# A change to a kernel

A Trainium2 kernel in raw Bass. Each change is traced through the code before it is run; then its result is given, and at the end why.

## The inputs

From the reference program:

~~~python
kernel_name = 'mk_gnn_preln_d1_gnn_r16_14283c'
_drawn_inputs = setup_inputs
def setup_inputs(seed: int=0):
    np.random.seed(seed)
    _w = jnp.asarray
    def _rec_inputs():
        import jax
        import jax.numpy as jnp
        _gk = jax.random.key(seed)
        x = -0.000202 + 1 * jax.random.normal(jax.random.fold_in(_gk, 1), (6250, 128), jnp.float32)
        src = jax.random.randint(jax.random.fold_in(_gk, 2), (200000,), 0, 6250, jnp.int32)
        dst = jnp.minimum((6250 * jax.random.uniform(jax.random.fold_in(_gk, 3), (200000,)) ** 2.0).astype(jnp.int32), 99999)
        _o = jnp.argsort(dst, stable=True)
        src = src[_o]
        dst = dst[_o]
        return (x, src, dst)
    x, src, dst = _rec_inputs()
    def _L0_gnn_setup():
        import jax, jax.numpy as jnp
        import numpy as np
        N = 3125
        E = 50000
        DIN = 128
        H = 256
        DOUT = 128
        NEG_SLOPE = 0.01
        def _lin(key, din, dout):
            return jax.random.normal(key, (din, dout), jnp.float32) * (1.0 / np.sqrt(din))
        def _sage_conv(x, src, dst, Wl, bl, Wr):
            agg = jax.ops.segment_max(x[src], dst, num_segments=x.shape[0])
            agg = jnp.where(jnp.isfinite(agg), agg, 0.0)
            return agg @ Wl + bl + x @ Wr
        key = jax.random.key(seed)
        ks = jax.random.split(key, 10)
        return {'x': jax.random.normal(ks[0], (N, DIN), jnp.float32), 'edge_index': jax.random.randint(ks[1], (2, E), 0, N, dtype=jnp.int64), 'Wl1': _lin(ks[2], DIN, H), 'bl1': jnp.zeros((H,), jnp.float32), 'Wr1': _lin(ks[3], DIN, H), 'Wl2': _lin(ks[4], H, H), 'bl2': jnp.zeros((H,), jnp.float32), 'Wr2': _lin(ks[5], H, H), 'Wl3': _lin(ks[6], H, DOUT), 'bl3': jnp.zeros((DOUT,), jnp.float32), 'Wr3': _lin(ks[7], H, DOUT)}
    _L0_gnn_all = _L0_gnn_setup()
    _L0_gnn_in = {k: v for k, v in _L0_gnn_all.items() if k in ('Wl1', 'bl1', 'Wr1', 'Wl2', 'bl2', 'Wr2', 'Wl3', 'bl3', 'Wr3')}
    del _L0_gnn_all
    return {'x': x, 'src': src, 'dst': dst, 'L0_gnn_Wl1': _L0_gnn_in['Wl1'], 'L0_gnn_bl1': _L0_gnn_in['bl1'], 'L0_gnn_Wr1': _L0_gnn_in['Wr1'], 'L0_gnn_Wl2': _L0_gnn_in['Wl2'], 'L0_gnn_bl2': _L0_gnn_in['bl2'], 'L0_gnn_Wr2': _L0_gnn_in['Wr2'], 'L0_gnn_Wl3': _L0_gnn_in['Wl3'], 'L0_gnn_bl3': _L0_gnn_in['bl3'], 'L0_gnn_Wr3': _L0_gnn_in['Wr3']}
def setup_inputs(seed=0):
    import zlib
    import numpy as np
    out = dict(_drawn_inputs(seed))
    spreads = {'L0_gnn_bl1': (0.0, 0.27), 'L0_gnn_bl2': (0.0, 0.1), 'L0_gnn_bl3': (0.0, 0.285)}
    factors = {}
    for name, (base, spread) in spreads.items():
        noise = np.random.default_rng([zlib.crc32(name.encode()), seed]).standard_normal(out[name].shape)
        drawn = base * np.exp(spread * noise) if base else spread * noise
        out[name] = jnp.asarray(drawn.astype(out[name].dtype))
    for name, factor in factors.items():
        out[name] = (out[name] * factor).astype(out[name].dtype)
    return out
~~~

## The kernel

This version passes the check below. Parts that the changes do not touch are left out, as marked.

~~~python
from contextlib import ExitStack
import concourse.bass as bass
from concourse import mybir
ALU = mybir.AluOpType
ACT = mybir.ActivationFunctionType
AXIS = mybir.AxisListType
F32 = mybir.dt.float32
BF16 = mybir.dt.bfloat16
I32 = mybir.dt.int32
U32 = mybir.dt.uint32
P = 128
LANE_BITS = 7
BLOCKS = 9
# ... lines 14 to 24 stand in the diff
TOP_EXPONENT = 0x7F000000
SLOPE = 0.01
EPS = 1e-5
NO_NODE = 1 << 20
def gnn_program(nc, x, src, dst, weights, out):
    NODES, F_IN = x.shape
    COLS = src.shape[1]
    TILES = NODES // P
    STEPS = -(-COLS // RING_COLS)
    LAST = COLS - (STEPS - 1) * RING_COLS
    TAIL_STEPS = TILES // TAIL_TILES
    PAIRS = TILES // 2
    assert TILES % TAIL_TILES == 0
    assert PAIRS < STEPS
    shapes = [wl.shape for wl, _, _ in weights]
# ... lines 40 to 52 stand in the diff
    widths = sorted({s[0] for s in shapes})
    logs = {w: nc.dram_tensor(f"running_max_log_{w}", (LOG_ROWS, w), F32).ap() for w in widths}
    with ExitStack() as ctx:
        def sb(name, shape, dt=F32):
            return ctx.enter_context(nc.sbuf_tensor(name, shape, dt))
        def ps(name, shape, dt=F32):
            return ctx.enter_context(nc.psum_tensor(name, shape, dt))
        def sem(name):
            return ctx.enter_context(nc.semaphore(name))
        ring = sb("ring", [P, RING_COLS * F_MAX])
# ... lines 63 to 65 left out
        HOT = P + TILES
        HOT_WORDS = RING_COLS * HOT // 2
        assert second >= TILES * F_IN and second + max(TILES * F_IN, HOT_WORDS) <= RING_COLS * F_MAX
        hot = ring[:, second:second + HOT_WORDS].bitcast(BF16).rearrange("p (c h) -> p c h", h=HOT)
        own = sb("own", [P, TILES * F_MAX])
        src_t = sb("src_t", [P, STEPS * RING_COLS], I32)
        dst_t = sb("dst_t", [P, COLS], I32)
        restart = sb("restart", [P, COLS])
# ... lines 74 to 81 stand in the diff
            wr_sb.append(sb(f"wr{l}", [P, k // P, n]))
# ... lines 83 to 89 stand in the diff
        upper = sb("upper", [P, P])
        ones = sb("ones", [P, P])
        prev_last = sb("prev_last", [P, 1], I32)
        cols = sb("cols", [P, 8])
        patch_row = sb("patch_row", [P, 1], I32)
# ... lines 95 to 105 left out
        zeros = sb("zeros", [P, 2 * F_MAX])
        empty_row = sb("empty_row", [1, F_MAX])
        no_hot = sb("no_hot", [P, HOT], BF16)
        upto = sb("upto", [P, TILES])
        ends = sb("ends", [P, TILES])
        zero_tiles = sb("zero_tiles", [P, TILES])
        h_in = [sb(f"h_in{b}", [P, F_MAX]) for b in range(2)]
        h_turned = [sb(f"h_turned{b}", [P, KC_MAX, P]) for b in range(2)]
# ... lines 114 to 129 stand in the diff
        stats_done, var_done, std_done, norm_ready = (
            sem("stats_done"), sem("var_done"), sem("std_done"), sem("norm_ready"))
        h0_scaled, h0_rest_done = sem("h0_scaled"), sem("h0_rest_done")
        h0_done, h0_stored, empty_stored = sem("h0_done"), sem("h0_stored"), sem("empty_stored")
        join_diag, join_spread = sem("join_diag"), sem("join_spread")
        index_staged, gathers_open = sem("index_staged"), sem("gathers_open")
# ... lines 136 to 141 stand in the diff
        in_turned, in_copied, own_mm, own_done = (
            sem("in_turned"), sem("in_copied"), sem("own_mm"), sem("own_done"))
# ... lines 144 to 157 stand in the diff
        next_row = nc.dram_tensor("sort_next_row", (SLOTS, 1), F32).ap()
        sorted_src = nc.dram_tensor("sorted_src", (P * COLS, 1), I32).ap()
        sorted_dst = nc.dram_tensor("sorted_dst", (P * COLS, 1), I32).ap()
        assert 2 * SLOTS <= RING_COLS * F_MAX
        bin_counts, bin_starts = ring[0:1, 0:SLOTS], ring[0:1, SLOTS:2 * SLOTS]
# ... lines 163 to 166 left out
        order_checked, order_summed, unsorted_known = (
            sem("order_checked"), sem("order_summed"), sem("unsorted_known"))
        sort_loaded = [sem(f"sort_loaded_{what}") for what in ("dst_row", "dst", "src")]
        sort_put = [sem(f"sort_put_{what}") for what in ("next_row", "src", "dst")]
        sort_free, sort_keyed, sort_fetched = sem("sort_free"), sem("sort_keyed"), sem("sort_fetched")
        sort_placed, sort_v, sort_open = sem("sort_placed"), sem("sort_v"), sem("sort_open")
        assert 2 * COLS * DMA < 1 << 16
# ... lines 174 to 184 stand in the diff
            return body[:, bass.ds((step * BLOCKS + b) * (BLOCK_COLS * w), columns * w)]
        block = ctx.enter_context(nc.Block())
        @block.gpsimd
        def _(pool):
            pool.iota(lane_i[:, :], [[1, P]], base=0, channel_multiplier=0).then_inc(iota_done, 1)
            pool.iota(part_i[:, 0:1], [[0, 1]], base=0, channel_multiplier=1).then_inc(iota_done, 1)
            pool.iota(part_i[:, 1:2], [[0, 1]], base=0, channel_multiplier=COLS).then_inc(iota_done, 1)
# ... lines 192 to 219 left out
            with pool.If(pool.value_load(unsorted[0:1, 0:1], min_val=0, max_val=1 << 24)):
# ... lines 221 to 239 left out
                with nc.allow_non_contiguous_dma(reason="one word of each partition's run of edges"):
                    pool.dma_start(prev_last[1:P, :], in_runs[0:P - 1, COLS - 1:COLS]).then_inc(sort_done, DMA)
                pool.wait_ge(sort_done, 6 * DMA)
            for l, (w, _n) in enumerate(shapes):
# ... lines 244 to 251 stand in the diff
                        if not first:
                            pool.wait_ge(logged[b], i * DMA + LOGGED[b] * l)
                        pool.sem_inc(gathers_open, 1)
                        for u in range(width(b, last)):
                            c = b * BLOCK_COLS + u
# ... lines 257 to 274 left out
                pool.indirect_dma_start(
                    logs[w], bass.IndirectOffsetOnAxis(ap=patch_row[:, 0:1].bitcast(U32), axis=0),
                    patch[:, 0:w], None,
# ... lines 278 to 294 stand in the diff
            dve.memset(eps[:, :], EPS).then_inc(const_done, 1)
            dve.memset(zero_tiles[:, :], 0.0).then_inc(const_done, 1)
            if COLS < STEPS * RING_COLS:
# ... lines 298 to 315 stand in the diff
                dve.wait_ge(x_loaded[s], DMA)
                if s:
                    dve.wait_ge(var_done, TAIL_TILES * s)
                for k in range(TAIL_TILES):
                    dve.bn_stats(stats[:, k, :], x_all[:, s * TAIL_TILES + k, :]).then_inc(stats_done, 1)
                dve.wait_ge(stats_done, TAIL_TILES * (s + 1))
                for k in range(TAIL_TILES):
                    dve.bn_aggr(mean_var[:, s * TAIL_TILES + k, :], stats[:, k, :]).then_inc(var_done, 1)
# ... lines 324 to 403 left out
            def stage_first_step():
                for b in range(BLOCKS):
                    dve.tensor_copy(index_stage[:, b, :], src_t[:, b * BLOCK_COLS:(b + 1) * BLOCK_COLS]
                                    ).then_inc(index_staged, 1)
# ... lines 408 to 431 left out
            dve.tensor_scalar(restart[:, 1:COLS], restart[:, 1:COLS], LOWEST, None, ALU.mult).then_inc(prep_done, 1)
            dve.memset(restart[:, 0:1], LOWEST).then_inc(prep_done, 1)
            dve.tensor_scalar(diag[:, 0, :], ident[:, :], cols[:, 2:3], None, ALU.mult).then_inc(join_diag, 1)
            dve.tensor_scalar(diag[:, 1, :], ident[:, :], cols[:, 3:4], None, ALU.mult).then_inc(join_diag, 1)
            dve.wait_ge(join_spread, 1)
            dve.tensor_scalar(join_row[:, :, :].rearrange("p a b -> p (a b)"), carry_ps[:, 0:2 * P],
# ... lines 438 to 477 stand in the diff
                if l == 0:
                    dve.wait_ge(count_ready, 1)
                    dve.tensor_copy(count[:, :], hist_ps[:, 0:TILES]).then_inc(ends_step, 1)
                    dve.wait_ge(count_spread, 1)
                    dve.tensor_copy(total[:, :], hist_ps[:, TILES:2 * TILES]).then_inc(ends_step, 1)
                    dve.wait_ge(ends_step, 2)
                    dve.tensor_tensor_scan(upto[:, :], total[:, :], zero_tiles[:, :], 0.0,
                                           ALU.add, ALU.add).then_inc(ends_step, 1)
# ... lines 486 to 499 left out
                for c in range(kc):
                    dve.tensor_tensor_scan(carry_scan[:, c, :], join_row[:, 1, :],
                                           carry_ps[:, c * P:(c + 1) * P], 0.0,
                                           ALU.add, ALU.max).then_inc(join_step, 1)
                for c in range(kc):
                    before = sum(s[0] for s in shapes[:l]) // P
                    dve.wait_ge(join_step, before + c + 1)
                    dve.tensor_tensor(incoming[:, c, 1:P], carry_scan[:, c, 0:P - 1],
                                      join_row[:, 0, 1:P], ALU.add).then_inc(incoming_ready, 1)
# ... lines 509 to 587 stand in the diff
            for f in range(2):
                mm = pe.matmul(carry_ps[:, f * P:(f + 1) * P], ones[:, :], diag[:, f, :],
                               start=True, stop=True)
            mm.then_inc(join_spread, 1)
# ... lines 592 to 629 stand in the diff
                    pe.matmul(hist_ps[:, 0:TILES], upper[:, :], count[:, :], start=True, stop=True)
                    pe.matmul(hist_ps[:, TILES:2 * TILES], ones[:, :], count[:, :],
                              start=True, stop=True).then_inc(count_spread, 1)
# ... lines 633 to 682 stand in the diff
                if s < TAIL_STEPS - 1:
                    deviation(s + 1)
                act.wait_ge(norm_ready, 2 * (s + 1))
                for k in range(s * TAIL_TILES, s * TAIL_TILES + ACT_TILES):
                    nc.scalar.activation(h0_all[:, k, :], x_all[:, k, :], ACT.Relu, bias=shift[:, k:k + 1],
                                         scale=rstd[:, k:k + 1]).then_inc(h0_done, 1)
            for b in range(3):
                nc.scalar.activation(agg[b][:, :], zeros[:, :], ACT.Copy).then_inc(agg_zeroed, 1)
            for l, (w, n) in enumerate(shapes):
# ... lines 692 to 724 stand in the diff
            h0_rows = tables[0].rearrange("(t p) f -> p t f", p=P)
            for s in range(TAIL_STEPS):
                t = slice(s * TAIL_TILES, (s + 1) * TAIL_TILES)
                sp.dma_start(x_all[:, t, :], x_rows[:, t, :]).then_inc(x_loaded[s], DMA)
                if s == 0:
                    sp.dma_start(dst_t[:, :], dst).then_inc(edges_loaded, DMA)
                    with nc.allow_non_contiguous_dma(reason="one word of each partition's run of edges"):
                        sp.dma_start(prev_last[1:P, :], dst[0:P - 1, COLS - 1:COLS]).then_inc(edges_loaded, DMA)
# ... lines 733 to 738 left out
            for w in widths:
                sp.dma_start(logs[w][P * COLS:LOG_ROWS, :], empty_row[:, 0:w]).then_inc(empty_stored, DMA)
            for s in range(TAIL_STEPS):
                t = slice(s * TAIL_TILES, (s + 1) * TAIL_TILES)
                sp.wait_ge(h0_done, ACT_TILES * (s + 1))
                sp.wait_ge(h0_rest_done, s + 1)
                sp.dma_start(h0_rows[:, t, :], h0_all[:, t, :]).then_inc(h0_stored, DMA)
            for l, (w, n) in enumerate(shapes):
# ... lines 747 to 768 stand in the diff
    from concourse.bass_utils import run_bass_kernel_spmd
    x = np.ascontiguousarray(inputs["x"])
    nodes, features = x.shape
    edges = inputs["src"].shape[0]
    group = P * TAIL_TILES
    rows = -(-nodes // group) * group
# ... lines 775 to 790 left out
    given = {
        name: nc.dram_tensor(name, a.shape, mybir.dt.from_np(a.dtype), kind="ExternalInput").ap()
# ... lines 793 to 799 left out
~~~

## The check

Each version is built for the chip and then run in the instruction-level simulator with its race detector on. The run must end, and the outputs must be finite and agree with the reference within bounds. A version can fail by a data race, a semaphore race, a deadlock, NaN or inf, wrong values, a read of memory that it has not written, or a refusal by the build. The simulator fills memory that was never written with NaN and refuses most reads of bytes that still belong to an earlier tile.

## Change 1, to the kernel above

~~~diff
--- before.py
+++ after.py
@@ -14,11 +14,11 @@
 BLOCK_COLS = 6
 RING_COLS = BLOCKS * BLOCK_COLS
 TAIL_TILES = 10
-TAIL_PAIRS = TAIL_TILES // 2
-SHARES = (0, 4, TAIL_TILES)
-BUFFERS = (0, 1, 0, 1, 2)
-REUSE = tuple(next(d for d in range(1, TAIL_PAIRS + 1) if BUFFERS[q - d] == BUFFERS[q])
-              for q in range(TAIL_PAIRS))
+STORES = 5
+BANKS = 3
+STEP_PAIRS = RING_COLS // 2
+BLOCK_PAIRS = BLOCK_COLS // 2
+PRIMED = BANKS
 ACT_TILES = 8
 DMA = 16
 LOWEST = -3.4028234663852886e38
@@ -40,13 +40,18 @@
     F_MAX = max(max(s) for s in shapes)
     KC_MAX = F_MAX // P
     LOG_ROWS = P * COLS + 1
-    SCANS_STEP = RING_COLS + 1
-    SCANS = (STEPS - 1) * SCANS_STEP + LAST + 1
+    SCANS = COLS + 1
+    LAST_PAIRS = -(-LAST // 2)
+    LIFTS = (STEPS - 1) * STEP_PAIRS + LAST_PAIRS
     STAGED = STEPS * BLOCKS
+    assert STEP_PAIRS % BANKS == 0 and BLOCK_COLS % 2 == 0
+    assert TILES % 2 == 0 and PAIRS % STORES == 0 and TILES < LAST
     def width(b, last):
         return max(0, min(BLOCK_COLS, LAST - b * BLOCK_COLS)) if last else BLOCK_COLS
     def used_blocks(last):
         return [b for b in range(BLOCKS) if width(b, last)]
+    def pairs_before(b, last):
+        return min(b * BLOCK_PAIRS, LAST_PAIRS) if last else b * BLOCK_PAIRS
     LANDED = [DMA * ((STEPS - 1) * BLOCK_COLS + width(b, True)) for b in range(BLOCKS)]
     LOGGED = [DMA * (STEPS - 1 + (width(b, True) > 0)) for b in range(BLOCKS)]
     tables = [nc.dram_tensor(f"features_{l}", (NODES, s[0]), F32).ap() for l, s in enumerate(shapes)]
@@ -74,8 +79,7 @@
         dst_lane = sb("dst_lane", [P, COLS], BF16)
         dst_tile = sb("dst_tile", [P, COLS], BF16)
         index_stage = sb("index_stage", [P, BLOCKS, BLOCK_COLS], I32)
-        end_row = sb("end_row", [P, TILES + TAIL_TILES], I32)
-        end_stage = [sb(f"end_stage{h}", [P, SHARES[h + 1] - SHARES[h]], I32) for h in range(2)]
+        end_row = sb("end_row", [P, TILES], I32)
         wl_sb, wr_sb, b_sb = [], [], []
         for l, (k, n) in enumerate(shapes):
             wl_sb.append(sb(f"wl{l}", [P, k // P, n]))
@@ -83,7 +87,6 @@
             b_sb.append(sb(f"b{l}", [1, n]))
         lane_i = sb("lane_i", [P, P], I32)
         lane = sb("lane", [P, P])
-        lane_bf = sb("lane_bf", [P, P], BF16)
         part_i = sb("part_i", [P, 2], I32)
         part = sb("part", [P, 2])
         ident = sb("ident", [P, P])
@@ -114,16 +117,17 @@
         agg = [sb(f"agg{b}", [P, 2 * F_MAX]) for b in range(3)]
         finite = [sb(f"finite{b}", [P, 2 * F_MAX], I32) for b in range(3)]
         z_sum = [sb(f"z_sum{b}", [P, 2 * F_MAX]) for b in range(3)]
-        h_out = [sb(f"h_out{k}", [P, 2 * F_MAX]) for k in range(TAIL_PAIRS)]
-        carry = sb("carry", [P, F_MAX])
+        h_out = [sb(f"h_out{k}", [P, 2 * F_MAX]) for k in range(STORES)]
         carry_scan = sb("carry_scan", [P, KC_MAX, P])
         incoming = sb("incoming", [P, KC_MAX, P])
         patch = sb("patch", [P, F_MAX])
         turn_ps = [ps(f"turn_ps{b}", [P, 512]) for b in range(3)]
         mm_ps = [ps(f"mm_ps{b}", [P, 512]) for b in range(3)]
-        hist_ps = mm_ps[2]
+        hist_ps = turn_ps[2]
         carry_ps = ps("carry_ps", [P, 512])
         back_ps = ps("back_ps", [P, 512])
+        scan_ps = [mm_ps[2], carry_ps, back_ps]
+        lane_ps = mm_ps[2][:, 256:256 + P]
         x_loaded = [sem(f"x_loaded{s}") for s in range(TAIL_STEPS)]
         edges_loaded, weights_loaded = sem("edges_loaded"), sem("weights_loaded")
         iota_done, const_done, prep_done = sem("iota_done"), sem("const_done"), sem("prep_done")
@@ -136,6 +140,7 @@
         landed = [sem(f"landed{b}") for b in range(BLOCKS)]
         scan_done = sem("scan_done")
         logged = [sem(f"logged{b}") for b in range(BLOCKS)]
+        lifted = sem("lifted")
         hot_ready, hot_used = sem("hot_ready"), [sem(f"hot_used{b}") for b in range(BLOCKS)]
         count_ready, count_spread, ends_step = sem("count_ready"), sem("count_spread"), sem("ends_step")
         in_loaded = [sem(f"in_loaded{b}") for b in range(2)]
@@ -144,14 +149,14 @@
         carry_turned, join_step, incoming_ready, incoming_turned = (
             sem("carry_turned"), sem("join_step"), sem("incoming_ready"), sem("incoming_turned"))
         patch_landed, patched, patch_stored = sem("patch_landed"), sem("patched"), sem("patch_stored")
-        end_staged = sem("end_staged")
-        end_landed = [sem(f"end_landed{k}") for k in range(TAIL_TILES)]
+        ends_open = sem("ends_open")
+        end_landed = [sem(f"end_landed{t}") for t in range(TILES)]
         agg_turned, mask_done, guard_open, agg_done = (
             sem("agg_turned"), sem("mask_done"), sem("guard_open"), sem("agg_done"))
-        z_ready, sum_done, act_done, h_done = (
-            sem("z_ready"), sem("sum_done"), sem("act_done"), sem("h_done"))
+        z_ready, sum_done, leaked, h_done = (
+            sem("z_ready"), sem("sum_done"), sem("leaked"), sem("h_done"))
         agg_zeroed = sem("agg_zeroed")
-        h_stored = [sem(f"h_stored{k}") for k in range(TAIL_PAIRS)]
+        h_stored = [sem(f"h_stored{k}") for k in range(STORES)]
         residual_loaded = sem("residual_loaded")
         BINS = NODES + 1
         SLOTS = BINS + P
@@ -174,11 +179,11 @@
         sort_bins, sort_done = sem("sort_bins"), sem("sort_done")
         sort_w, sort_x = sem("sort_w"), sem("sort_x")
         LAYERS = len(shapes)
-        CONSTS = 15
+        CONSTS = 14
         PREP = 14
         ENDS = 7
         N_WEIGHTS = 3 * LAYERS * DMA
-        PER_OUT = TAIL_STEPS * DMA
+        PER_OUT = PAIRS // STORES * DMA
         def log_block(l, step, b, columns):
             w = shapes[l][0]
             body = logs[w][0:P * COLS, :].rearrange("(p c) f -> p (c f)", p=P)
@@ -244,8 +249,8 @@
                 if l == 0:
                     pool.wait_ge(h0_stored, DMA * TAIL_STEPS)
                 else:
-                    for b in range(TAIL_PAIRS):
-                        pool.wait_ge(h_stored[b], PER_OUT * l + DMA)
+                    for b in range(STORES):
+                        pool.wait_ge(h_stored[b], PER_OUT * l)
                 def gather(i, first, last):
                     for b in used_blocks(last):
                         pool.wait_ge(index_staged, i * BLOCKS + (STAGED * l + b + 1))
@@ -278,17 +283,13 @@
                 ).then_inc(patch_stored, DMA)
                 pool.wait_ge(patch_stored, DMA * (l + 1))
                 pool.wait_ge(empty_stored, DMA * len(widths))
-                with pool.Fori(0, TAIL_STEPS) as i:
-                    for k in range(TAIL_TILES):
-                        h = int(k >= SHARES[1])
-                        if k in SHARES:
-                            pool.wait_ge(end_staged, i * 2 + (2 * (TAIL_STEPS + 1) * l + h + 1))
-                            pool.sem_inc(gathers_open, 1)
-                        pool.indirect_dma_start(
-                            ring[:, k * w:(k + 1) * w], None, logs[w],
-                            bass.IndirectOffsetOnAxis(
-                                ap=end_stage[h][:, k - SHARES[h]:k - SHARES[h] + 1].bitcast(U32), axis=0),
-                        ).then_inc(end_landed[k], DMA)
+                pool.wait_ge(ends_step, ENDS)
+                pool.sem_inc(ends_open, 1)
+                for t in range(TILES):
+                    pool.indirect_dma_start(
+                        ring[:, t * w:(t + 1) * w], None, logs[w],
+                        bass.IndirectOffsetOnAxis(ap=end_row[:, t:t + 1].bitcast(U32), axis=0),
+                    ).then_inc(end_landed[t], DMA)
         @block.vector
         def _(dve):
             dve.memset(ones[:, :], 1.0).then_inc(const_done, 1)
@@ -298,18 +299,16 @@
                 dve.memset(src_t[:, COLS:STEPS * RING_COLS], 0).then_inc(const_done, 1)
             else:
                 dve.sem_inc(const_done, 1)
-            dve.memset(end_row[:, TILES:TILES + TAIL_TILES], 0).then_inc(const_done, 1)
             dve.memset(incoming[:, :, :], LOWEST).then_inc(const_done, 1)
-            dve.memset(carry[:, :], 0.0).then_inc(scan_done, 1)
             dve.memset(empty_row[:, :], LOWEST).then_inc(const_done, 1)
             dve.memset(no_hot[:, :], 0.0).then_inc(const_done, 1)
             dve.memset(zeros[:, :], 0.0).then_inc(const_done, 1)
             dve.memset(prev_last[0:1, :], -1).then_inc(const_done, 1)
             dve.wait_ge(iota_done, 3)
             dve.tensor_copy(lane[:, :], lane_i[:, :]).then_inc(const_done, 1)
-            dve.tensor_copy(lane_bf[:, :], lane_i[:, :]).then_inc(const_done, 1)
+            dve.tensor_copy(lane_ps, lane_i[:, :]).then_inc(const_done, 1)
             dve.tensor_copy(part[:, :], part_i[:, :]).then_inc(const_done, 1)
-            dve.wait_ge(const_done, 13)
+            dve.wait_ge(const_done, 12)
             dve.tensor_scalar(ident[:, :], lane[:, :], part[:, 0:1], None, ALU.is_equal).then_inc(const_done, 1)
             dve.tensor_scalar(upper[:, :], lane[:, :], part[:, 0:1], None, ALU.is_ge).then_inc(const_done, 1)
             def statistics(s):
@@ -438,40 +437,40 @@
                               -LOWEST, LOWEST, ALU.mult, ALU.add).then_inc(join_diag, 1)
             for l, (w, n) in enumerate(shapes):
                 kc = w // P
-                dve.wait_ge(const_done, CONSTS)
-                if l:
-                    dve.wait_ge(index_staged, STAGED * l)
-                    stage_first_step()
+                def slot(c):
+                    return scan_ps[c // 2 % BANKS][:, c % 2 * w:(c % 2 + 1) * w]
+                def make_hot(i, b, wd):
+                    dve.wait_ge(hot_used[b], i + 1)
+                    at = bass.ds(i * RING_COLS + b * BLOCK_COLS, wd)
+                    cols_b = slice(b * BLOCK_COLS, b * BLOCK_COLS + wd)
+                    dve.tensor_tensor(hot[:, cols_b, 0:P],
+                                      lane_ps.unsqueeze(1).to_broadcast([P, wd, P]),
+                                      dst_lane[:, at].unsqueeze(2).to_broadcast([P, wd, P]),
+                                      ALU.is_equal).then_inc(hot_ready, 1)
+                    dve.tensor_tensor(hot[:, cols_b, P:HOT],
+                                      lane_ps[:, 0:TILES].unsqueeze(1).to_broadcast([P, wd, TILES]),
+                                      dst_tile[:, at].unsqueeze(2).to_broadcast([P, wd, TILES]),
+                                      ALU.is_equal).then_inc(hot_ready, 1)
                 def scan_step(i, last):
                     for b in used_blocks(last):
+                        if l == 0:
+                            make_hot(i, b, width(b, last))
                         dve.wait_ge(landed[b], i * (DMA * BLOCK_COLS) + (LANDED[b] * l + DMA * width(b, last)))
-                        if not last:
-                            dve.wait_ge(edges_loaded, 3 * DMA)
-                            dve.tensor_copy(
-                                index_stage[:, b, :],
-                                src_t[:, bass.ds(i * RING_COLS + (RING_COLS + b * BLOCK_COLS), BLOCK_COLS)],
-                            ).then_inc(index_staged, 1)
-                        if l == 0:
-                            dve.wait_ge(hot_used[b], i + 1)
                         for u in range(width(b, last)):
                             c = b * BLOCK_COLS + u
-                            here = ring[:, c * w:(c + 1) * w]
-                            before = ring[:, (c - 1) * w:c * w] if c else carry[:, 0:w]
-                            dve.wait_ge(scan_done, i * SCANS_STEP + (SCANS * l + c + 1))
+                            if c % 2 == 0:
+                                dve.wait_ge(lifted, i * STEP_PAIRS + (LIFTS * l + c // 2 + 1))
+                            dve.wait_ge(scan_done, i * RING_COLS + (SCANS * l + c + 1))
                             dve.scalar_tensor_tensor(
-                                out=here, in0=before, scalar=restart[:, bass.ds(i * RING_COLS + c, 1)],
-                                in1=here, op0=ALU.add, op1=ALU.max).then_inc(scan_done, 1)
-                            if l == 0:
-                                dve.tensor_scalar(hot[:, c, 0:P], lane_bf[:, :],
-                                                  dst_lane[:, bass.ds(i * RING_COLS + c, 1)], None,
-                                                  ALU.is_equal).then_inc(hot_ready, 1)
-                                dve.tensor_scalar(hot[:, c, P:HOT], lane_bf[:, 0:TILES],
-                                                  dst_tile[:, bass.ds(i * RING_COLS + c, 1)], None,
-                                                  ALU.is_equal).then_inc(hot_ready, 1)
-                    columns = LAST if last else RING_COLS
-                    dve.wait_ge(scan_done, i * SCANS_STEP + (SCANS * l + columns + 1))
-                    dve.tensor_copy(carry[:, 0:w], ring[:, (columns - 1) * w:columns * w]
-                                    ).then_inc(scan_done, 1)
+                                out=slot(c), in0=slot(c - 1 if c else RING_COLS - 1),
+                                scalar=restart[:, bass.ds(i * RING_COLS + c, 1)],
+                                in1=ring[:, c * w:(c + 1) * w], op0=ALU.add, op1=ALU.max).then_inc(scan_done, 1)
+                dve.wait_ge(const_done, CONSTS)
+                if l == 0:
+                    dve.wait_ge(h0_stored, DMA * TAIL_STEPS)
+                else:
+                    dve.wait_ge(lifted, LIFTS * l + PRIMED)
+                dve.memset(slot(RING_COLS - 1), 0.0).then_inc(scan_done, 1)
                 with dve.Fori(0, STEPS - 1) as i:
                     scan_step(i, False)
                 scan_step(STEPS - 1, True)
@@ -509,79 +508,46 @@
                 dve.wait_ge(incoming_turned, l + 1)
                 dve.wait_ge(patch_landed, DMA * (l + 1))
                 dve.tensor_tensor(patch[:, 0:w], patch[:, 0:w], back_ps[:, 0:w], ALU.max).then_inc(patched, 1)
-                def stage_ends(h, tile):
-                    at = tile + SHARES[h]
-                    size = SHARES[h + 1] - SHARES[h]
-                    dve.tensor_copy(end_stage[h][:, :], end_row[:, bass.ds(at, size)]).then_inc(end_staged, 1)
-                def mask(i, q):
-                    b = BUFFERS[q % TAIL_PAIRS]
-                    dve.wait_ge(agg_turned, i * TAIL_PAIRS + (PAIRS * l + q + 1))
+                def mask(q):
+                    b = q % 3
+                    dve.wait_ge(agg_turned, PAIRS * l + q + 1)
                     dve.tensor_scalar(finite[b][:, 0:2 * w], turn_ps[b][:, 0:2 * w].bitcast(I32),
                                       TOP_EXPONENT, TOP_EXPONENT, ALU.bitwise_and, ALU.bitwise_xor
                                       ).then_inc(mask_done, 1)
-                def guard(i, q):
-                    b = BUFFERS[q % TAIL_PAIRS]
-                    dve.wait_ge(mask_done, i * TAIL_PAIRS + (PAIRS * l + q + 1))
-                    dve.wait_ge(agg_zeroed, i * TAIL_PAIRS + (PAIRS * l + q + 4 - REUSE[q % TAIL_PAIRS]))
+                def guard(q):
+                    b = q % 3
+                    dve.wait_ge(mask_done, PAIRS * l + q + 1)
+                    dve.wait_ge(agg_zeroed, PAIRS * l + 3 + max(0, q - 2))
                     dve.sem_inc(guard_open, 1)
                     dve.copy_predicated(agg[b][:, 0:2 * w], finite[b][:, 0:2 * w], turn_ps[b][:, 0:2 * w]
                                         ).then_inc(agg_done, 1)
-                def add_own(i, q):
-                    dve.wait_ge(z_ready, i * TAIL_PAIRS + (PAIRS * l + q + 1))
-                    dve.tensor_tensor(z_sum[BUFFERS[q]][:, 0:2 * n], mm_ps[BUFFERS[q]][:, 0:2 * n],
-                                      own[:, bass.ds(i * (TAIL_TILES * n) + q * (2 * n), 2 * n)],
-                                      ALU.add).then_inc(sum_done, 1)
-                def leaky(i, q):
-                    made, z = h_out[q % TAIL_PAIRS], z_sum[BUFFERS[q % TAIL_PAIRS]]
-                    dve.wait_ge(h_stored[q % TAIL_PAIRS], i * DMA + (PER_OUT * l + DMA * (1 + q // TAIL_PAIRS)))
-                    dve.wait_ge(sum_done, i * TAIL_PAIRS + (PAIRS * l + q + 1))
-                    dve.scalar_tensor_tensor(out=made[:, 0:2 * n], in0=z[:, 0:2 * n], scalar=SLOPE,
-                                             in1=z[:, 0:2 * n], op0=ALU.mult, op1=ALU.max
-                                             ).then_inc(h_done if l < LAYERS - 1 else act_done, 1)
-                def residual(i, q):
-                    if l == LAYERS - 1:
-                        made = h_out[q % TAIL_PAIRS]
-                        dve.wait_ge(act_done, i * TAIL_PAIRS + (q + 1))
-                        dve.tensor_tensor(made[:, 0:2 * n], made[:, 0:2 * n],
-                                          own[:, bass.ds(i * (TAIL_TILES * n) + (TILES * n + q * 2 * n), 2 * n)],
-                                          ALU.add).then_inc(h_done, 1)
-                dve.wait_ge(ends_step, ENDS)
-                if l:
-                    dve.wait_ge(end_staged, 2 * (TAIL_STEPS + 1) * l)
-                stage_ends(0, 0)
-                stage_ends(1, 0)
+                def add_own(q):
+                    b = q % 3
+                    dve.wait_ge(z_ready, PAIRS * l + q + 1)
+                    dve.wait_ge(leaked, PAIRS * l + max(0, q - 2))
+                    dve.tensor_tensor(z_sum[b][:, 0:2 * n], mm_ps[b][:, 0:2 * n],
+                                      own[:, q * 2 * n:(q + 1) * 2 * n], ALU.add).then_inc(sum_done, 1)
+                def residual(q):
+                    made = h_out[q % STORES]
+                    dve.wait_ge(leaked, PAIRS * l + q + 1)
+                    dve.tensor_tensor(made[:, 0:2 * n], made[:, 0:2 * n],
+                                      own[:, TILES * n + q * 2 * n:TILES * n + (q + 1) * 2 * n],
+                                      ALU.add).then_inc(h_done, 1)
                 dve.wait_ge(own_done, TILES * (l + 1))
                 if l == LAYERS - 1:
                     dve.wait_ge(residual_loaded, DMA)
-                def tail(i, first, last):
-                    for q in range(1, TAIL_PAIRS + 1 - last):
-                        mask(i, q)
-                        if 2 * q + 2 in SHARES:
-                            stage_ends(SHARES.index(2 * q + 2) - 1, i * TAIL_TILES + TAIL_TILES)
-                        if q > 1 or not first:
-                            leaky(i, q - 2)
-                        guard(i, q)
-                        add_own(i, q - 1)
-                        if q > 1 or not first:
-                            residual(i, q - 2)
-                    if last:
-                        leaky(i, TAIL_PAIRS - 2)
-                        add_own(i, TAIL_PAIRS - 1)
-                        residual(i, TAIL_PAIRS - 2)
-                        leaky(i, TAIL_PAIRS - 1)
-                        residual(i, TAIL_PAIRS - 1)
-                mask(0, 0)
-                guard(0, 0)
-                tail(0, True, False)
-                with dve.Fori(1, TAIL_STEPS - 1) as i:
-                    tail(i, False, False)
-                tail(TAIL_STEPS - 1, False, True)
+                for q in range(PAIRS + 2):
+                    if q < PAIRS:
+                        mask(q)
+                        guard(q)
+                    if 1 <= q <= PAIRS:
+                        add_own(q - 1)
+                    if q >= 2 and l == LAYERS - 1:
+                        residual(q - 2)
         @block.tensor
         def _(pe):
             for b in range(BLOCKS):
                 pe.sem_inc(hot_used[b], 1)
-            for k in range(TAIL_PAIRS):
-                pe.sem_inc(h_stored[k], DMA)
             pe.wait_ge(order_checked, 3)
             pe.matmul(back_ps[:, 0:1], ones[:, :], cols[:, 5:6], start=True, stop=True).then_inc(order_summed, 1)
             pe.wait_ge(join_diag, 2)
@@ -592,38 +558,47 @@
             pe.wait_ge(weights_loaded, N_WEIGHTS)
             for l, (w, n) in enumerate(shapes):
                 kc = w // P
+                def own_turn(j, p):
+                    pe.wait_ge(in_loaded[p], j * DMA + DMA * (PAIRS * l + 1))
+                    for c in range(kc):
+                        turn = pe.transpose(turn_ps[p][:, c * P:(c + 1) * P],
+                                            h_in[p][:, c * P:(c + 1) * P], ident[:, :])
+                    turn.then_inc(in_turned, 1)
+                def own_project(j, p):
+                    pe.wait_ge(in_copied, j * 2 + (TILES * l + p + 1))
+                    for c in range(kc):
+                        pe.matmul(mm_ps[p][:, 0:n], h_turned[p][:, c, :], wr_sb[l][:, c, :],
+                                  start=(c == 0), stop=False)
+                    pe.matmul(mm_ps[p][:, 0:n], ones[0:1, :], b_sb[l][:, :],
+                              start=False, stop=True).then_inc(own_mm, 1)
                 def own_pair(j):
                     for p in range(2):
-                        pe.wait_ge(in_loaded[p], j * DMA + DMA * (PAIRS * l + 1))
-                        for c in range(kc):
-                            turn = pe.transpose(turn_ps[p][:, c * P:(c + 1) * P],
-                                                h_in[p][:, c * P:(c + 1) * P], ident[:, :])
-                        turn.then_inc(in_turned, 1)
-                        pe.wait_ge(in_copied, j * 2 + (TILES * l + p + 1))
-                        for c in range(kc):
-                            pe.matmul(mm_ps[p][:, 0:n], h_turned[p][:, c, :], wr_sb[l][:, c, :],
-                                      start=(c == 0), stop=False)
-                        pe.matmul(mm_ps[p][:, 0:n], ones[0:1, :], b_sb[l][:, :],
-                                  start=False, stop=True).then_inc(own_mm, 1)
-                def histogram(i, last):
-                    for b in used_blocks(last):
-                        pe.wait_ge(hot_ready, i * (2 * RING_COLS) + 2 * (b * BLOCK_COLS + width(b, last)))
-                        for u in range(width(b, last)):
-                            c = b * BLOCK_COLS + u
-                            mm = pe.matmul(hist_ps[:, 0:TILES], hot[:, c, 0:P], hot[:, c, P:HOT],
-                                           start=False, stop=False, skip_group_check=True)
-                        mm.then_inc(hot_used[b], 1)
+                        own_turn(j, p)
+                        own_project(j, p)
+                def histogram(i, b, last):
+                    pe.wait_ge(hot_ready, i * (2 * BLOCKS) + 2 * (b + 1))
+                    for u in range(width(b, last)):
+                        c = b * BLOCK_COLS + u
+                        mm = pe.matmul(hist_ps[:, 0:TILES], hot[:, c, 0:P], hot[:, c, P:HOT],
+                                       start=False, stop=False, skip_group_check=True)
+                    mm.then_inc(hot_used[b], 1)
                 if l == 0:
                     pe.wait_ge(const_done, CONSTS)
                     pe.matmul(hist_ps[:, 0:TILES], no_hot[:, 0:P], no_hot[:, P:HOT],
                               start=True, stop=False, skip_group_check=True)
                     with pe.Fori(0, PAIRS) as i:
-                        histogram(i, False)
-                        own_pair(i)
+                        for b in range(BLOCKS):
+                            histogram(i, b, False)
+                            if b in (0, 4):
+                                own_turn(i, b // 4)
+                            elif b in (2, 6):
+                                own_project(i, b // 4)
                     if STEPS - 1 > PAIRS:
                         with pe.Fori(PAIRS, STEPS - 1) as i:
-                            histogram(i, False)
-                    histogram(STEPS - 1, True)
+                            for b in range(BLOCKS):
+                                histogram(i, b, False)
+                    for b in used_blocks(True):
+                        histogram(STEPS - 1, b, True)
                     pe.matmul(hist_ps[:, 0:TILES], no_hot[:, 0:P], no_hot[:, P:HOT],
                               start=False, stop=True, skip_group_check=True).then_inc(count_ready, 1)
                     pe.wait_ge(ends_step, 1)
@@ -633,50 +608,52 @@
                 else:
                     with pe.Fori(0, PAIRS) as i:
                         own_pair(i)
-                pe.wait_ge(scan_done, SCANS * (l + 1) + 1)
+                pe.wait_ge(lifted, LIFTS * (l + 1) + PRIMED)
                 for c in range(kc):
-                    turn = pe.transpose(carry_ps[:, c * P:(c + 1) * P], carry[:, c * P:(c + 1) * P],
-                                        ident[:, :])
+                    turn = pe.transpose(carry_ps[:, c * P:(c + 1) * P],
+                                        ring[:, (LAST - 1) * w + c * P:(LAST - 1) * w + (c + 1) * P], ident[:, :])
                 turn.then_inc(carry_turned, 1)
                 pe.wait_ge(incoming_ready, sum(s[0] for s in shapes[:l + 1]) // P)
                 for c in range(kc):
                     turn = pe.transpose(back_ps[:, c * P:(c + 1) * P], incoming[:, c, :], ident[:, :])
                 turn.then_inc(incoming_turned, 1)
-                def turn_pair(i, q):
-                    b = BUFFERS[q % TAIL_PAIRS]
+                def turn_pair(q):
+                    b = q % 3
+                    if q >= 3:
+                        pe.wait_ge(agg_done, PAIRS * l + q - 2)
                     for t in range(2):
-                        k = (2 * q + t) % TAIL_TILES
-                        pe.wait_ge(end_landed[k], i * DMA + DMA * (TAIL_STEPS * l + q // TAIL_PAIRS + 1))
+                        k = 2 * q + t
+                        pe.wait_ge(end_landed[k], DMA * (l + 1))
                         for c in range(kc):
                             turn = pe.transpose(turn_ps[b][:, t * w + c * P:t * w + (c + 1) * P],
                                                 ring[:, k * w + c * P:k * w + (c + 1) * P], ident[:, :])
                     turn.then_inc(agg_turned, 1)
-                def project_pair(i, q):
-                    b = BUFFERS[q]
-                    pe.wait_ge(agg_done, i * TAIL_PAIRS + (PAIRS * l + q + 1))
+                def project_pair(q):
+                    b = q % 3
+                    pe.wait_ge(agg_done, PAIRS * l + q + 1)
+                    if q >= 3:
+                        pe.wait_ge(sum_done, PAIRS * l + q - 2)
                     for t in range(2):
                         for c in range(kc):
                             mm = pe.matmul(mm_ps[b][:, t * n:(t + 1) * n],
                                            agg[b][:, t * w + c * P:t * w + (c + 1) * P],
                                            wl_sb[l][:, c, :], start=(c == 0), stop=(c == kc - 1))
                     mm.then_inc(z_ready, 1)
-                def tail(i, last):
-                    for q in range(1, TAIL_PAIRS + 1 - last):
-                        turn_pair(i, q)
-                        project_pair(i, q - 1)
-                    if last:
-                        project_pair(i, TAIL_PAIRS - 1)
                 pe.wait_ge(own_done, TILES * (l + 1))
-                turn_pair(0, 0)
-                with pe.Fori(0, TAIL_STEPS - 1) as i:
-                    tail(i, False)
-                tail(TAIL_STEPS - 1, True)
+                if l == 0:
+                    pe.wait_ge(ends_step, ENDS)
+                turn_pair(0)
+                for q in range(1, PAIRS):
+                    turn_pair(q)
+                    project_pair(q - 1)
+                project_pair(PAIRS - 1)
         @block.scalar
         def _(act):
             def deviation(s):
                 t = slice(s * TAIL_TILES, (s + 1) * TAIL_TILES)
                 act.wait_ge(var_done, TAIL_TILES * (s + 1))
                 nc.scalar.activation(std[:, t], mean_var[:, t, 1], ACT.Sqrt, bias=eps[:, 0:1]).then_inc(std_done, 1)
+            act.sem_inc(lifted, PRIMED)
             act.wait_ge(const_done, CONSTS)
             deviation(0)
             for s in range(TAIL_STEPS):
@@ -692,33 +669,68 @@
                 if l == 0:
                     act.wait_ge(h0_stored, DMA * TAIL_STEPS)
                 else:
-                    for b in range(TAIL_PAIRS):
-                        act.wait_ge(h_stored[b], PER_OUT * l + DMA)
+                    for b in range(STORES):
+                        act.wait_ge(h_stored[b], PER_OUT * l)
                 if l == LAYERS - 1:
                     act.dma_start(own[:, TILES * n:TILES * (n + F_IN)].rearrange("p (t f) -> p t f", f=F_IN),
                                   x.rearrange("(t p) f -> p t f", p=P)).then_inc(residual_loaded, DMA)
                 def load(tile, p):
                     act.dma_start(h_in[p][:, 0:w], tables[l][bass.ds(tile * P, P), :]).then_inc(in_loaded[p], DMA)
-                def copy_pair(j, more):
-                    for p in range(2):
-                        act.wait_ge(in_turned, j * 2 + (TILES * l + p + 1))
-                        nc.scalar.activation(h_turned[p][:, :, :].rearrange("p c m -> p (c m)")[:, 0:w],
-                                             turn_ps[p][:, 0:w], ACT.Copy).then_inc(in_copied, 1)
-                        if more:
-                            load(j * 2 + (p + 2), p)
-                        act.wait_ge(own_mm, j * 2 + (TILES * l + p + 1))
-                        act.wait_ge(weights_loaded, N_WEIGHTS)
-                        nc.scalar.activation(own[:, bass.ds(j * (2 * n) + p * n, n)], mm_ps[p][:, 0:n],
-                                             ACT.Copy).then_inc(own_done, 1)
+                def lift(i, b, last):
+                    for j in range(pairs_before(b, last), pairs_before(b + 1, last)):
+                        c, wd = 2 * j, min(2, LAST - 2 * j) if last else 2
+                        act.wait_ge(scan_done, i * RING_COLS + (SCANS * l + 1 + c + wd))
+                        nc.scalar.activation(ring[:, c * w:(c + wd) * w], scan_ps[j % BANKS][:, 0:wd * w],
+                                             ACT.Copy).then_inc(lifted, 1)
+                def stage(i, b, last):
+                    if last:
+                        if l < LAYERS - 1:
+                            nc.scalar.activation(index_stage[:, b, :],
+                                                 src_t[:, b * BLOCK_COLS:(b + 1) * BLOCK_COLS],
+                                                 ACT.Copy).then_inc(index_staged, 1)
+                    else:
+                        nc.scalar.activation(
+                            index_stage[:, b, :],
+                            src_t[:, bass.ds(i * RING_COLS + (RING_COLS + b * BLOCK_COLS), BLOCK_COLS)],
+                            ACT.Copy).then_inc(index_staged, 1)
+                def keep_turned(j, p, more):
+                    act.wait_ge(in_turned, j * 2 + (TILES * l + p + 1))
+                    nc.scalar.activation(h_turned[p][:, :, :].rearrange("p c m -> p (c m)")[:, 0:w],
+                                         turn_ps[p][:, 0:w], ACT.Copy).then_inc(in_copied, 1)
+                    if more:
+                        load(j * 2 + (p + 2), p)
+                def keep_own(j, p):
+                    act.wait_ge(own_mm, j * 2 + (TILES * l + p + 1))
+                    act.wait_ge(weights_loaded, N_WEIGHTS)
+                    nc.scalar.activation(own[:, bass.ds(j * (2 * n) + p * n, n)], mm_ps[p][:, 0:n],
+                                         ACT.Copy).then_inc(own_done, 1)
+                def lift_step(i, last, own_tiles, more):
+                    for b in used_blocks(last):
+                        lift(i, b, last)
+                        stage(i, b, last)
+                        if own_tiles and b in (0, 4):
+                            keep_turned(i, b // 4, more)
+                        elif own_tiles and b in (2, 6):
+                            keep_own(i, b // 4)
                 load(0, 0)
                 load(1, 1)
-                with act.Fori(0, PAIRS - 1) as j:
-                    copy_pair(j, True)
-                copy_pair(PAIRS - 1, False)
-                with act.Fori(0, TAIL_STEPS) as i:
-                    for q in range(TAIL_PAIRS):
-                        act.wait_ge(z_ready, i * TAIL_PAIRS + (PAIRS * l + q + 1))
-                        nc.scalar.activation(agg[BUFFERS[q]][:, :], zeros[:, :], ACT.Copy).then_inc(agg_zeroed, 1)
+                with act.Fori(0, PAIRS - 1) as i:
+                    lift_step(i, False, True, True)
+                lift_step(PAIRS - 1, False, True, False)
+                if STEPS - 1 > PAIRS:
+                    with act.Fori(PAIRS, STEPS - 1) as i:
+                        lift_step(i, False, False, False)
+                lift_step(STEPS - 1, True, False, False)
+                for q in range(PAIRS):
+                    b = q % 3
+                    act.wait_ge(z_ready, PAIRS * l + q + 1)
+                    nc.scalar.activation(agg[b][:, :], zeros[:, :], ACT.Copy).then_inc(agg_zeroed, 1)
+                    act.wait_ge(sum_done, PAIRS * l + q + 1)
+                    kept = PER_OUT * l + DMA * (q // STORES)
+                    if kept:
+                        act.wait_ge(h_stored[q % STORES], kept)
+                    nc.scalar.activation(h_out[q % STORES][:, 0:2 * n], z_sum[b][:, 0:2 * n], ACT.Prelu,
+                                         alpha=SLOPE).then_inc(leaked, 1)
         @block.sync
         def _(sp):
             x_rows = x.rearrange("(t p) f -> p t f", p=P)
@@ -747,22 +759,24 @@
                 def log_step(i, last):
                     for b in used_blocks(last):
                         c, columns = b * BLOCK_COLS, width(b, last)
-                        sp.wait_ge(scan_done, i * SCANS_STEP + (SCANS * l + c + columns + 2))
+                        sp.wait_ge(lifted, i * STEP_PAIRS + (LIFTS * l + PRIMED + pairs_before(b + 1, last)))
                         sp.dma_start(log_block(l, i, b, columns), ring[:, c * w:(c + columns) * w]
                                      ).then_inc(logged[b], DMA)
                 with sp.Fori(0, STEPS - 1) as i:
                     log_step(i, False)
                 log_step(STEPS - 1, True)
                 made = tables[l + 1] if l < LAYERS - 1 else out
-                with sp.Fori(0, TAIL_STEPS) as i:
-                    for q in range(TAIL_PAIRS):
-                        sp.wait_ge(h_done, i * TAIL_PAIRS + (PAIRS * l + q + 1))
-                        rows = made[bass.ds(i * (TAIL_TILES * P) + q * (2 * P), 2 * P), :]
-                        sp.dma_start(rows.rearrange("(t p) f -> p t f", p=P),
-                                     h_out[q][:, 0:2 * n].rearrange("p (t f) -> p t f", f=n)
-                                     ).then_inc(h_stored[q], DMA)
-            for b in range(TAIL_PAIRS):
-                sp.wait_ge(h_stored[b], PER_OUT * LAYERS + DMA)
+                for q in range(PAIRS):
+                    if l < LAYERS - 1:
+                        sp.wait_ge(leaked, PAIRS * l + q + 1)
+                    else:
+                        sp.wait_ge(h_done, q + 1)
+                    rows = made[q * 2 * P:(q + 1) * 2 * P, :]
+                    sp.dma_start(rows.rearrange("(t p) f -> p t f", p=P),
+                                 h_out[q % STORES][:, 0:2 * n].rearrange("p (t f) -> p t f", f=n)
+                                 ).then_inc(h_stored[q % STORES], DMA)
+            for b in range(STORES):
+                sp.wait_ge(h_stored[b], PER_OUT * LAYERS)
 def kernel(**inputs):
     import numpy as np
     import concourse.bacc as bacc
~~~

### Trace

1. Hunks in order.
- Constants: `STORES`, `BANKS`, `STEP_PAIRS` and `PRIMED` replace the tail's `BUFFERS` tables.
- Counts: `SCANS = COLS + 1`, `LIFTS`, `pairs_before`.
- SBUF: `end_stage`, `lane_bf`, `carry` go; `end_row` shrinks.
- PSUM: `hist_ps` becomes `turn_ps[2]`; `scan_ps` is `mm_ps[2]`, `carry_ps`, `back_ps`; `lane_ps` is columns 256:384 of `mm_ps[2]`.
- Semaphores: `lifted`, `ends_open`, `leaked`, one `end_landed` per tile, five `h_stored`.
- Pool: 50 unrolled end gathers into `ring`.
- DVE: scan into PSUM, blockwise `make_hot`, unrolled tail.
- PE: interleaved histogram and own work, carry transpose from `ring`, unrolled tail.
- ACT: lifts, index staging, Prelu.
- SP: waits on `lifted`, `leaked`, `h_done`.

2. Sizes. 6250 nodes round to 6400, so `TILES` 50 and `PAIRS` 25. 200000 edges over 128 partitions give about 1563 columns (the padding code is left out). Then `STEPS` is 29, `LAST` 51, `LAST_PAIRS` 26, `LIFTS` 28*27+26 = 782, `SCANS` 1564. The asserts hold: 27 % 3 = 0, 25 % 5 = 0, 50 < 51. PSUM stays at eight banks; SBUF shrinks.

3. Does `const_done` still add up? ones, eps, zero_tiles, src, incoming, empty_row, no_hot, zeros, prev_last make nine; lane, lane_ps, part make 12; ident and upper make 14. `wait_ge(const_done, 12)` and `CONSTS = 14` match.

4. Scan and lift. The memset takes `scan_done` to 1. Column 0 waits for 1, reads `slot(53)` (`back_ps`, second half) and writes `mm_ps[2]`. Pair j waits `lifted >= j+1` with three primed, so pair j-3, the same bank's former user, has been lifted. Step 1 pair 0 waits for 28, meaning 25 real lifts; bank 2's pair 26 is only read and survives until pair 2. In the last step pair 25 has `wd = 1`: the lift waits `28*54 + 1 + 50 + 1 = 1564`, the layer's exact total. Layer 1 then begins its memset after `lifted` 785. No circular wait appears.

5. Are the scan operands legal? `scalar_tensor_tensor` has one PSUM tensor (`in0`), one SBUF tensor and an SBUF scalar; `make_hot` has `lane_ps` in PSUM and the bf16 index in SBUF. The Trainium skill's PSUM page allows one PSUM tensor input, and the PSUM writes are fp32.

6. Does the scan destroy `lane_ps`? Layer 0 has w = 128, so a slot pair covers columns 0:256 of `mm_ps[2]`. `make_hot` runs only when `l == 0`; layer 1's 512-column use comes later.

7. PSUM banks across engines. After columns c and c+1, ACT lifts bank j; DVE's column c+2 reads `slot(c+1)` in that same bank. `make_hot` can also read `lane_ps` while ACT lifts `mm_ps[2]`. No printed wait separates these reads. The Trainium skill says on its PSUM page that ScalarE and VectorE reads of one bank and quadrant collide on silicon. Both accesses are reads, so no value order is at stake; whether the simulator's detector counts two reads is not settled by the code. A write against a read in one bank is excluded: DVE writes bank j only after its lift, and ACT reads only after both columns. This stays an open risk.

8. Hot region. `make_hot` now runs before the `landed` wait, so could it overwrite `h0_all` while SP stores it? `dve.wait_ge(h0_stored, DMA * TAIL_STEPS)` closes that. `hot_ready` rises by 2 per block, 18 per step; PE waits `i*18 + 2*(b+1)`. The last step has nine used blocks, block 8 of width 3. `hot_used[b]` gates reuse.

9. Index staging moves to ACT. Layer 0: nine from DVE, 28*9 from ACT, total 261 = `STAGED`; the last step adds nine for layer 1. ACT overwrites `index_stage[b]` after a lift that implies `landed[b]`, so the gather has read it. Trip 27 reads columns up to 1566, whose tail the memset covers. Copy computes in fp32, and indices below 6250 are exact. The removed `edges_loaded` wait: DVE's first staging reads `src_t`, and every lift follows from that; the lines before it are left out.

10. Own work. PE order per trip is turn 0, project 0, turn 1, project 1; ACT's blocks 0, 2, 4, 6 match. `own_project(i,0)` waits `in_copied`, whose copy follows `keep_own(i-1,0)` on ACT, so `mm_ps[0]` is free. At b = 6 PE needs hot block 6, already made before the scan ACT has just lifted, and the copy ACT made at its block 4: no cycle.

11. Log and carry. SP waits for the block's lifts before its DMA; the gather waits `logged`. PE transposes ring column 50 after all lifts. End gathers fill columns 0 to 49, so column 50 is untouched. The waits between logging and the patch are left out.

12. Tail. `turn_pair(3)` waits `agg_done` 1; `project_pair(3)` waits `sum_done` 1; `guard(3)` waits `agg_zeroed` 4; `add_own(3)` waits `leaked` 1. Each names the user three back. Middle, q = 10: ACT waits `h_stored[0]` 32, both earlier stores. Last: `add_own(24)` at q = 25, `residual(24)` at q = 26. ACT's Prelu(q-2) needs the sum from DVE iteration q-1, so `residual(q-2)` cannot lock. `hist_ps` in `turn_ps[2]` is protected by PE's `ends_step` wait in layer 0. `mm_ps[2]` is free of scans after the full `lifted` wait.

13. Layer borders. Each `h_stored` rises 5*16 = 80 per layer; Pool and ACT wait `80*l`, the end waits 240. The removed PE priming matches. `mm_ps[0]` from pair 24 is read before its store, and `in_loaded` follows that store. The residual region of `own` is loaded after the same wait.

14. Prelu with `alpha=SLOPE` gives max(z, 0.01z); the Trainium skill describes Prelu taking its slope from `alpha`. Printed semaphores total about 154, within the 256 on the core, of which some are reserved.

15. Every ordering and count traced closes. The riskiest new access is DVE's `in0=slot(c - 1 ...)` beside ACT's lift; its data are protected by `dve.wait_ge(lifted, ...)`, leaving only two reads in one bank. Legality of integer Copy and Prelu is a smaller risk. The forecast is a pass, with a bank conflict as the chief alternative.

Verdict before the run: it passes the check (chance of passing: 73 in 100).

### Result

The version failed with a data race.

~~~text
PsumBankConflict: PSUM bank conflict (core 0): DVE READ(mm_ps2) and the earlier Activation READ(mm_ps2) both use PSUM bank 5, partitions 0-31, and nothing orders them: the earlier instruction is Activation instruction #51 and engine DVE is only synchronized with Activation instructions through #45.
Prior Instruction I-6857 : ACT Activation wait:S[scan_done]>=R[Activation_tmp_6854] out=[dt.float32@ring_set:[[13824, 128], [1, 256]]] in=[dt.float32@mm_ps2_set:[[512, 128], [1, 256]], 0, 1, 0] func=ActivationFunctionType.Copy  update:S[lifted]++1
Current Instruction I-2483 : DVE TensorScalarPtr out=[dt.float32@carry_ps_set:[[512, 128], [1, 128]]] in=[dt.float32@mm_ps2_set+128:[[512, 128], [1, 128]], dt.float32@restart_set:R[DVE_tmp_2486][[1563, 128], [1, 1]], dt.float32@ring_set+256:[[13824, 128], [1, 128]]] op0=AluOpType.add reverse0=False op1=AluOpType.max reverse1=False apply_transpose=False is_tensor_scalar_addr=False is_scalar_tensor_tensor=True is_tensor_tensor_scan=False negate_second_output=False  update:S[scan_done]++1
~~~

## Trying a fix

Step 7 found this: Activation's lift of pair 0 reads `mm_ps2` while DVE column 2 reads `mm_ps2_set+128`, which is `slot(1)`, in bank 5. The lift must follow that column; `make_hot` must likewise wait for the block's earlier `mm_ps[2]` lift.

~~~diff
--- before.py
+++ after.py
@@ -455,4 +455,5 @@
                     for b in used_blocks(last):
                         if l == 0:
+                            dve.wait_ge(lifted, i * STEP_PAIRS + (LIFTS * l + b * BLOCK_PAIRS + 1))
                             make_hot(i, b, width(b, last))
                         dve.wait_ge(landed[b], i * (DMA * BLOCK_COLS) + (LANDED[b] * l + DMA * width(b, last)))
@@ -680,5 +681,6 @@
                     for j in range(pairs_before(b, last), pairs_before(b + 1, last)):
                         c, wd = 2 * j, min(2, LAST - 2 * j) if last else 2
-                        act.wait_ge(scan_done, i * RING_COLS + (SCANS * l + 1 + c + wd))
+                        seen = min(c + wd + 1, LAST) if last else c + wd + 1
+                        act.wait_ge(scan_done, i * RING_COLS + (SCANS * l + 1 + seen))
                         nc.scalar.activation(ring[:, c * w:(c + wd) * w], scan_ps[j % BANKS][:, 0:wd * w],
                                              ACT.Copy).then_inc(lifted, 1)
~~~

A lift now starts after the next pair's first column has read its bank; the final lift still waits for 1564. The early `lifted` wait clears `mm_ps[2]` before `lane_ps` is read. Lift 26 now needs the next step's column 0, whose gather needs only block 0 logged and staged, so no cycle closes. Integer Copy, Prelu or the unrolled tail may hide a second fault. Chance of passing: 77 in 100.

The patched version stopped with an error in the simulator.

~~~text
NotImplementedError: the simulator doesn't model ACTIVATE function Prelu
~~~

### A second try, on top of the first

No bank conflict is reported now, so the first fault is likely gone, and the run stops at a call that it hid. The message names the ACTIVATE function `Prelu`, which the simulator does not model. The only printed use is the tail's `h_out` line, put in by the change in place of `leaky` on DVE. Of the functions that the kernel already uses on ACT, `Relu`, `Copy` and `Sqrt`, none alone gives max(z, 0.01z). The repair must write it, raise `leaked` 25 times per layer, and keep the waits on `sum_done` and `h_stored`. DVE's former `scalar_tensor_tensor` does this with operations that the scan's neighbours use. It runs at q-2, before `residual(q - 2)`; ACT keeps only the zeroing of `agg`. Two engines must not both raise `leaked`.

~~~diff
--- before.py
+++ after.py
@@ -529,4 +529,13 @@
                     dve.tensor_tensor(z_sum[b][:, 0:2 * n], mm_ps[b][:, 0:2 * n],
                                       own[:, q * 2 * n:(q + 1) * 2 * n], ALU.add).then_inc(sum_done, 1)
+                def leaky(q):
+                    z = z_sum[q % 3]
+                    kept = PER_OUT * l + DMA * (q // STORES)
+                    if kept:
+                        dve.wait_ge(h_stored[q % STORES], kept)
+                    dve.wait_ge(sum_done, PAIRS * l + q + 1)
+                    dve.scalar_tensor_tensor(out=h_out[q % STORES][:, 0:2 * n], in0=z[:, 0:2 * n], scalar=SLOPE,
+                                             in1=z[:, 0:2 * n], op0=ALU.mult, op1=ALU.max
+                                             ).then_inc(leaked, 1)
                 def residual(q):
                     made = h_out[q % STORES]
@@ -544,6 +553,8 @@
                     if 1 <= q <= PAIRS:
                         add_own(q - 1)
-                    if q >= 2 and l == LAYERS - 1:
-                        residual(q - 2)
+                    if q >= 2:
+                        leaky(q - 2)
+                        if l == LAYERS - 1:
+                            residual(q - 2)
         @block.tensor
         def _(pe):
@@ -728,10 +739,4 @@
                     act.wait_ge(z_ready, PAIRS * l + q + 1)
                     nc.scalar.activation(agg[b][:, :], zeros[:, :], ACT.Copy).then_inc(agg_zeroed, 1)
-                    act.wait_ge(sum_done, PAIRS * l + q + 1)
-                    kept = PER_OUT * l + DMA * (q // STORES)
-                    if kept:
-                        act.wait_ge(h_stored[q % STORES], kept)
-                    nc.scalar.activation(h_out[q % STORES][:, 0:2 * n], z_sum[b][:, 0:2 * n], ACT.Prelu,
-                                         alpha=SLOPE).then_inc(leaked, 1)
         @block.sync
         def _(sp):
~~~

No `Prelu` call remains, and `leaked` still rises once per pair, 25 per layer. `add_own(q - 1)` waits for `leaky(q - 4)` at most, made in an earlier iteration; `h_stored` waits name stores of earlier pairs, so no cycle closes. The layer border still follows all stores. A fault in later layers or in the 512-column scan could still show, since the first run past layer 0 is this one. Chance of passing: 82 in 100.

The patched version passed the check.

The final pass confirms both patches together, not the early `make_hot` wait alone; no chip run was made. Both shared reads of `mm_ps[2]` are now ordered, but ACT's leaky step returns to DVE. The first try's "The lift must follow that column" names one cure, not the only one: column 2 could instead have waited for lift 0. The first try's "needs only block 0 logged and staged" is too narrow: on Pool that gather queues behind the previous step's block 8 gather, which, after the first step, waits for block 8's log from one step earlier still. That log follows an earlier lift 26, so no cycle closes. The loop that calls `gather` is in left-out lines, so the order of Pool's steps is read from its arguments.

## Why change 1 failed

The rule for the race is on the PSUM skill page: no two engines may touch one bank and quadrant unordered, reads against reads included. In layer 0's first step, lift 0 and column 2 both wait for `scan_done` 3. Before, scan state and `lane_bf` lay in SBUF. On silicon an overlap risks wrong data; this kernel was not run there. The second fault's rule: an ACTIVATE function must be one that the simulator models. That is a limit of this check; the message shows no fault of `Prelu` on the chip.

The trace in hindsight. Step 7 named the pair in "No printed wait separates these reads", then assumed that "no value order is at stake" and left read against read unsettled. The page it cited measured wrong data from such reads. The equal wait values, 3 and 3, show that the overlap was invited.

Step 15's "Every ordering and count traced closes" contradicts step 7, and the `lifted` wait it names protects overwriting, not this shared read. Step 7 also named `make_hot` beside a lift of `mm_ps[2]`; no run reported that conflict, and the patched version orders it with a `lifted` wait.

Step 14 checked what Prelu computes, and step 15 held its legality a smaller risk. The first try's run stopped there, at a fault that the race had hidden.

To carry over. When a scan's state moves into PSUM and another engine evacuates it, compare the wait values of the evacuation and of the next instruction that accesses the same bank. Treat unordered accesses by two different engines to one bank and quadrant as a fault, two reads included. Check too that the simulator models each newly used function.
